# A change to a kernel

A Trainium2 kernel in raw Bass. Each change is traced through the code before it is run; then its result is given, and at the end why.

## The inputs

From the reference program:

~~~python
kernel_name = 'mk_flamingo_gated_d1_seqx_r4_1c551d'
~~~

The reference program's inputs, by name, type and shape:

~~~text
x: float32 [32, 128, 256]
ctx_768: float32 [32, 128, 192]
g_xattn: float32 [1]
g_ffn: float32 [1]
L0_xattn_Wq: float32 [256, 1024]
L0_xattn_Wk: float32 [192, 1024]
L0_xattn_Wv: float32 [192, 1024]
L0_xattn_Wo: float32 [1024, 256]
L0_xattn_bo: float32 [256]
L0_ffn_gate_w: float32 [8, 256]
L0_ffn_fc1_w: float32 [8, 1024, 256]
L0_ffn_fc1_b: float32 [8, 1, 1024]
L0_ffn_fc2_w: float32 [8, 1024, 256]
L0_ffn_fc2_b: float32 [8, 1, 256]
~~~

## The kernel

This version passes the check below. Parts that the changes do not touch are left out, as marked.

~~~python
import concourse.bass as bass
from concourse import mybir
from contextlib import ExitStack
P = 128
B, S, D, DE = 32, 128, 256, 192
HEADS, DH = 16, 64
INNER = HEADS * DH
E, H = 8, 1024
N = B * S
CAP = 2 * ((N + E - 1) // E)
EPS = 1e-5
SCALE = 1.0 / 8.0
GB = 4
NG = B // GB
TOK = GB * S
NP = HEADS // 2
DK = D // P
HALF = INNER // 2
R2 = DE - P
HK = H // P
EH = CAP // P
W = D + 2
BIG = 65536.0
V_AHEAD = 2
ROUND_UP = (20480 - 18464) // 4
LINE_UP = 64 // 4
def pass_gate(eng, sem):
    eng.sem_inc(sem, 1)
# ... lines 29 to 33 left out
        self.mask, self.before = sb(f"mask{tag}", [P, 2, nb + 1, E]), sb(f"before{tag}", [P, 2, nb + 1, E])
        self.place, self.loc = sb(f"place{tag}", [P, 3, nb, E]), sb(f"loc{tag}", [P, 3, nb])
        self.late, self.slot = sb(f"late{tag}", [P, 2, nb]), sb(f"slot{tag}", [P, 2, nb])
        self.slots = sb(f"slots{tag}", [P, 2, nb], u32)
class Steps:
    def __init__(self, eng, sem):
        self.eng, self.sem, self.base, self.n = eng, sem, 0, 0
    def mark(self, ins):
        ins.then_inc(self.sem, 1)
        self.n += 1
        return self.n
    def after(self, n=None):
        self.eng.wait_ge(self.sem, self.base + (self.n if n is None else n))
    def enter(self, base):
        self.base, self.n = base, 0
# ... lines 49 to 59 left out
def gated_block(nc, x, ctxT, g_x, g_f, wq, wk, wv, wo, bo, gateT, fc1T, fc1b, fc2, fc2b, out):
    f32 = mybir.dt.float32
    disp = nc.dram_tensor("disp", [E * CAP, W], f32, kind="Internal").ap()
# ... lines 63 to 65 left out
    with ExitStack() as keep:
        def sem(name):
            return keep.enter_context(nc.semaphore(name))
        fixed = keep.enter_context(nc.sbuf_tensor("fixed", [P, W + 2], f32))
        blank, tanh_g = fixed[:, 0:W], fixed[:, W:W + 2]
        taken = keep.enter_context(nc.sbuf_tensor("taken", [P, 2, 2, E], f32))
        ident = keep.enter_context(nc.sbuf_tensor("ident", [P, P], f32))
        first = keep.enter_context(nc.sbuf_tensor("first", [P, E, EH], f32))
        keep.enter_context(nc.sbuf_tensor("round_up", [P, ROUND_UP], f32))
        w1_raw = keep.enter_context(nc.sbuf_tensor("w1_raw", [P, DK, H], f32))
# ... lines 76 to 83 stand in the diff
        with ExitStack() as ctx:
            experts(nc, ctx, block, sem, out_rows, disp, fc1T, fc1b, fc2, fc2b, shared)
def keep_warm(nc, bank, lhsT, rhs, count):
    for _ in range(count):
        nc.tensor.matmul(bank[:, 0:rhs.shape[-1]], lhsT, rhs, start=True, stop=True)
def load_first_layer(sp, fc1T, e, w1_raw, done_sem):
    sp.dma_start(w1_raw[:, :, :], fc1T[bass.ds(e, 1), :, :].rearrange("o (k p) h -> p (o k) h", p=P)).then_inc(done_sem, 16)
def load_second_layer(sp, fc2, e, w2_raw, done_sem):
    sp.dma_start(w2_raw[:, :, :], fc2[bass.ds(e, 1), :, :].rearrange("o (k p) d -> p (o k) d", p=P)).then_inc(done_sem, 16)
def load_expert(sp, fc1T, fc2, e, w1_raw, w2_raw, done1, done2):
    load_first_layer(sp, fc1T, e, w1_raw, done1)
    load_second_layer(sp, fc2, e, w2_raw, done2)
def attention(nc, ctx, block, sem, x_v, out_v, disp, ctxT, g_x, g_f, wq, wk, wv, wo, bo, gateT, fc1T, fc2, shared):
    f32, f32r, i32, u32 = mybir.dt.float32, mybir.dt.float32r, mybir.dt.int32, mybir.dt.uint32
# ... lines 98 to 104 stand in the diff
    wv_h, wv_l, wv_d = (sb(n, [P, INNER], f32r) for n in ("wv_h", "wv_l", "wv_d"))
    wv_e = sb("wv_e", [P, INNER], f32r)
    v_sb = sb("v_sb", [P, 2, GB, HALF])
    xT_h, xT_l = sb("xT_h", [P, DK, TOK], f32r), sb("xT_l", [P, DK, TOK], f32r)
    c_h, c_l, c_d, c_t = ([sb(f"{n}{par}", [P, TOK], f32r) for par in range(2)] for n in ("c_h", "c_l", "c_d", "c_t"))
    c_raw = sb("c_raw", [P, 2, TOK])
    work = sb("work", [P, 2 * 1024])
    probs = [work[:, 0:1024].rearrange("p (s k) -> p s k", s=8), sb("probs_odd", [P, 2 * GB, P])]
    xn2T = work[:, 1024:2048].rearrange("p (k t) -> p k t", k=DK)
    rows = sb("rows", [P, 3, GB, D])
    xn, xr, x1 = (rows[:, n] for n in range(3))
    flat_rows = rows.rearrange("p a b d -> p a (b d)")
    q_sb, k_sb = sb("q_sb", [P, TOK]), [sb(f"k_sb{par}", [P, TOK]) for par in range(2)]
    pT = sb("pT", [P, 2, TOK])
    sb("line_up", [P, LINE_UP])
# ... lines 120 to 128 stand in the diff
    stats2, mv2, rstd2 = sb("stats2", [P, GB, 6]), sb("mv2", [P, GB, 2]), sb("rstd2", [P, GB])
    var1, var2, mhalf = sb("var1", [P, GB]), sb("var2", [P, GB]), sb("mhalf", [P, GB])
    shift1, shift2 = sb("shift1", [P, GB]), sb("shift2", [P, GB])
    minus_mean = sb("minus_mean", [P, GB])
# ... lines 133 to 137 left out
    halves = [Route(sb, f"_half{h}", GB // 2, u32) for h in range(2)]
    pair_sum = sb("pair_sum", [P, 2, E])
    token = sb("token", [P, GB])
    rank = sb("rank", [P, E, EH])
    lower_half = sb("lower_half", [P, 1])
    def ps(name):
        return ctx.enter_context(nc.psum_tensor(name, [P, TOK], f32))
    key_bank, value_bank, query_bank, out_bank = ps("key_bank"), ps("value_bank"), ps("query_bank"), ps("out_bank")
    score = [ps("score0"), ps("score1")]
    probT = [ps("probT0"), ps("probT1")]
    (
        s_consts, s_wo_in, s_c_in, s_x_in, s_xr_in, s_small_in, s_w_hi,
        s_w_lo, s_tanh, s_bias_o, s_blank, s_q_ready, s_k_ready, s_v_ready, s_s_ready, s_pt_ready,
        s_av_ready, s_o_ready, s_xt_ready, s_lg_ready, s_pr_ready, s_packed, s_f_ready, s_at_hi,
# ... lines 152 to 160 stand in the diff
        "av_ready", "o_ready", "xt_ready", "lg_ready", "pr_ready", "packed", "f_ready", "at_hi",
# ... lines 162 to 170 stand in the diff
        return {
            "O0": (s_o_done, 2 * g - 1), "O1": (s_o_done, 2 * g), "XA": (s_xa_done, g), "XB": (s_xb_done, g),
            "LT": (s_lt_done, g), "LX": (s_lg_done, g), "PR": (s_pr_done, g), "GC": (s_gc_done, 1),
# ... lines 174 to 178 left out
    def last_bank(b):
        return (query_bank, value_bank, score[0], score[1])[b]
# ... lines 181 to 183 left out
    def _(sp):
        def load_x(g, dst, done_sem):
            sp.dma_start(rows[:, dst], x_v[:, bass.ds(g * GB, GB), :]).then_inc(done_sem, 16)
        def load_ctx(g):
            cols = bass.ds(g * TOK, TOK)
            sp.dma_start(c_raw[:, 0, :], ctxT[0:P, cols]).then_inc(s_c_in, 16)
            sp.dma_start(c_raw[0:R2, 1, :], ctxT[P:DE, cols]).then_inc(s_c_in, 16)
            sp.dma_start(c_raw[R2:P, 1, :], ctxT[P:DE, cols]).then_inc(s_c_in, 16)
# ... lines 192 to 198 left out
        for half in range(2):
            cols = slice(half * HALF, (half + 1) * HALF)
            load_kv(wv, wv_raw[half], half, s_wv_in[half])
            if half == 0:
                sp.dma_start(w1_raw[:, :, 0:P], wq[:, 0:P].rearrange("(k p) n -> p k n", p=P)).then_inc(s_pair_in, 16)
                sp.dma_start(wk_raw[0][:, 0:P], wk[0:P, 0:P]).then_inc(s_pair_in, 16)
                sp.dma_start(wk_raw[0][0:R2, HALF:HALF + P], wk[P:DE, 0:P]).then_inc(s_pair_in, 16)
                sp.dma_start(wk_raw[0][R2:P, HALF:HALF + P], wk[P:DE, 0:P]).then_inc(s_pair_in, 16)
                pair_cols = slice(P, HALF)
                sp.dma_start(w1_raw[:, :, pair_cols], wq[:, pair_cols].rearrange("(k p) n -> p k n", p=P)).then_inc(s_wq_in[0], 16)
# ... lines 209 to 211 left out
            else:
                sp.dma_start(w1_raw[:, :, cols], wq[:, cols].rearrange("(k p) n -> p k n", p=P)).then_inc(s_wq_in[1], 16)
                load_kv(wk, wk_raw[1], 1, s_wk_in[1])
        for k, (src, n) in enumerate(((g_x, 0), (g_f, 1))):
            sp.dma_start(tanh_g[:, n:n + 1], src.rearrange("(o n) -> o n", o=1).to_broadcast([P, 1])).then_inc(s_small_in, 16)
        sp.dma_start(bias_o[:, :], bo.rearrange("(o n) -> o n", o=1).to_broadcast([P, D])).then_inc(s_small_in, 16)
        sp.dma_start(gate_sb[:, :, :], gateT.rearrange("(k p) e -> p k e", p=P)).then_inc(s_small_in, 16)
        sp.dma_start(w2_raw[:, :, :], wo.rearrange("(j p) n -> p j n", p=P)).then_inc(s_wo_in, 16)
        def iteration(g, nxt, has_prev):
            if nxt is not None:
                sp.wait_ge(s_f_ready, 2 * g + 2)
                load_x(nxt, 0, s_x_in)
            if g < NG - 2:
                sp.wait_ge(s_c_ready, g + 2)
# ... lines 226 to 231 left out
        def store(g, whole):
            sp.wait_ge(s_stats2, whole)
            sp.dma_start(out_v[:, bass.ds(g * GB, GB), :], x1).then_inc(s_x1_out, 16)
        sp.wait_ge(s_c_ready, 1)
# ... lines 236 to 238 left out
        sp.dma_start(disp.rearrange("(t p) w -> p t w", p=P),
                     blank[:, :].unsqueeze(1).to_broadcast([P, E * CAP // P, W])).then_inc(s_blank_out, 16)
        iteration(1, 2, True)
        sp.wait_ge(s_w_lo, 3)
        sp.wait_ge(s_w_rest, 4)
        load_expert(sp, fc1T, fc2, 0, w1_raw, w2_raw, s_e0_in, s_e0_in)
        for g in range(2, NG - 1):
            iteration(g, g + 1, True)
# ... lines 247 to 255 stand in the diff
    def _(pool):
        me = Steps(pool, s_pool_self)
        me.mark(nc.gpsimd.memset(ident[:, :], 0.0))
        me.mark(nc.gpsimd.memset(tri[:, :], 1.0))
        nc.gpsimd.memset(ones[:, :], 1.0)
        nc.gpsimd.memset(lower_half[:, :], 0.0)
        nc.gpsimd.memset(mhalf[:, :], -0.5)
        for r in (route, *halves):
            nc.gpsimd.memset(r.mask[:, :, :, :], 0.0)
            nc.gpsimd.memset(r.before[:, :, :, :], 0.0)
        me.mark(nc.gpsimd.memset(taken[:, :, :, :], 0.0))
        me.after()
        nc.gpsimd.affine_select(out=ident[:, :], in_=ident[:, :], compare_op=ALU.not_equal, fill=1.0, base=0,
                                pattern=[[-1, P]], channel_multiplier=1)
        nc.gpsimd.affine_select(out=tri[:, :], in_=tri[:, :], compare_op=ALU.is_gt, fill=0.0, base=0,
# ... lines 271 to 277 stand in the diff
        nc.gpsimd.memset(blank[:, D:D + 1], float(N))
        nc.gpsimd.memset(blank[:, D + 1:W], 0.0).then_inc(s_blank, 1)
        me.mark(nc.gpsimd.iota(token[:, :], pattern=[[P, GB]], base=-TOK, channel_multiplier=1,
                               allow_small_or_imprecise_dtypes=True))
        me.after()
        pool.sem_inc(s_consts, 1)
        def copy(out_, in_):
            return nc.gpsimd.tensor_scalar(out_, in_, 1.0, 0.0, ALU.mult, ALU.add)
# ... lines 286 to 291 left out
        def split_ctx(n):
# ... lines 293 to 301 left out
            nc.gpsimd.tensor_tensor(d[:, :], c_raw[:, 1, :], t[:, :].bitcast(f32), ALU.subtract).then_inc(s_c_ready, 1)
        rstd(mv1, var1, rstd1, s_stats1, 1, s_rstd1)
        pool.wait_ge(s_rstd1, 1)
        pool.wait_ge(s_minus_mean, 1)
        nc.gpsimd.tensor_tensor(shift1[:, :], minus_mean[:, :], rstd1[:, :], ALU.mult).then_inc(s_shift, 1)
        def split(pieces):
# ... lines 308 to 316 left out
            pool.sem_inc(s_w_rest, 1)
# ... lines 318 to 327 left out
        def add_bias(g):
# ... lines 329 to 332 left out
            last.then_inc(s_xr_ready, 1)
# ... lines 334 to 338 left out
        def row_ready(n):
            pool.wait_ge(s_xn2_ready, n)
            pool.wait_ge(s_gexp, n)
            pool.wait_ge(s_slot_ready, n)
            pool.wait_ge(s_packed, n)
# ... lines 344 to 348 left out
        def prepare(g):
            pool.wait_ge(s_disp_done, g)
            next_tokens()
            copy(packed[:, :, D], token[:, :]).then_inc(s_packed, 1)
            row_ready(g)
        def scatter_alone(g, j):
            for b in range(GB):
                pool.wait_ge(s_disp, 16 * (2 * GB * (g - 1) + GB * j + b))
                scatter(route.slots, packed, j, b)
        def scatter_last_but_one(g):
            for j in range(2):
                pool.wait_ge(s_disp, 16 * (2 * GB * (g - 1) + GB * j))
                for b in range(GB):
                    scatter(route.slots, packed, j, b)
        def dispatched(g):
            if isinstance(g, int) and g == 0:
                pool.wait_ge(s_blank_out, 16)
            else:
                pool.wait_ge(s_disp, 16 * 2 * GB * g)
            pool.sem_inc(s_disp_done, 1)
        def iteration(g, has_prev, has_next):
# ... lines 370 to 388 left out
            if g == NG - 1:
                add_bias(NG)
                prepare(g)
# ... lines 392 to 413 stand in the diff
        for g in range(NG):
            iteration(g, g > 0, g < NG - 1)
        finish()
    @block.tensor
    def _(pe):
        mm = nc.tensor.matmul
        pe.wait_ge(s_consts, 1)
        def query(u):
# ... lines 422 to 429 left out
            if u == NP // 2:
                pe.wait_ge(s_w_rest, 2)
# ... lines 432 to 436 left out
        def keys_main(i):
# ... lines 438 to 445 left out
            if i == NP // 2:
                pe.wait_ge(s_w_rest, 3)
            if j == 0:
                pe.wait_ge(s_c_ready, g + 1)
# ... lines 450 to 453 left out
        def keys_rest(i):
            g, j = divmod(i, NP)
            c = slice(j * P, (j + 1) * P)
            mm(key_bank[:, :], wk_e[0:R2, c], c_d[g % 2][0:R2, :], start=False, stop=True).then_inc(s_k_ready, 1)
        def values_main(bank, i):
# ... lines 459 to 461 left out
            if n == 0:
                pe.wait_ge(s_c_ready, g + 1)
            if i == GB:
                pe.wait_ge(s_w_rest, 1)
# ... lines 466 to 469 left out
        def values_rest(bank, i):
# ... lines 471 to 473 left out
            mm(bank[:, :], c_t[g % 2][R2:P, keys], wv_e[R2:P, cols], start=False, stop=True).then_inc(s_v_ready, 1)
        def front(bank, k):
            for b in range(GB):
                last = nc.tensor.transpose(bank[:, b * P:(b + 1) * P], xn[:, b, k * P:(k + 1) * P], ident[:, :])
            last.then_inc(s_f_ready, 1)
# ... lines 479 to 529 left out
        def misc(kind, bank, g):
# ... lines 531 to 546 left out
            elif kind == "LX":
                pe.wait_ge(s_lt_done, g)
                nc.tensor.transpose(bank[:, 0:P], logitsT[:, :], ident[:, :]).then_inc(s_lg_ready, 1)
            elif kind == "GC":
                pe.wait_ge(s_small_in, 64)
                mm(bank[:, 0:E], ones[:, :], gate_sb[:, 0, :], start=True, stop=False)
                mm(bank[:, 0:E], ones[:, :], gate_sb[:, 1, :], start=False, stop=True).then_inc(s_gc_ready, 1)
# ... lines 554 to 617 left out
        def wait_warm(bank, count):
            keep_warm(nc, bank, wk_h[:, 0:P], wk_h[:, 0:TOK], count)
        def finish():
            def transpose_x1(half):
                pe.wait_ge(s_o_done, 2 * NG - 1 + half)
                pe.wait_ge((s_pt_done0, s_pt_done1)[half], 8 * NG)
                for k in range(DK):
                    for b in range(2):
                        last = nc.tensor.transpose(probT[half][:, (2 * k + b) * P:(2 * k + b + 1) * P],
                                                   x1[:, 2 * half + b, k * P:(k + 1) * P], ident[:, :])
                last.then_inc(s_xt_ready, 1)
            def logits_half(half):
                pe.wait_ge(s_xa_done, NG + half)
                for b in (2 * half, 2 * half + 1):
                    for k in range(DK):
# ... lines 633 to 638 stand in the diff
            project_pairs((4,), (1,))
            pe.wait_ge(s_at_split, STEPS - 2)
            weigh_values(STEPS - 2)
            project_pairs((2, 3, 4), (0,))
# ... lines 643 to 646 left out
            project_pairs((0,), late)
            weigh_values(STEPS - 1)
            project_pairs((1, 2), late)
            project_pairs((7,), early)
            project_pairs((3, 4), late)
            transpose_x1(0)
# ... lines 653 to 673 stand in the diff
    @block.scalar
    def _(act):
        def high(out_, in_, scale=1.0):
            return nc.scalar.activation(out_, in_, ACT.Copy, scale=scale)
        act.wait_ge(s_c_in, 48)
        high(c_h[0][:, :], c_raw[:, 0, :]).then_inc(s_c0_hi, 1)
        act.wait_ge(s_consts, 1)
        high(c_t[0][:, :], c_raw[:, 1, :], lower_half[:, 0:1]).then_inc(s_c0_hi, 1)
        act.wait_ge(s_shift, 1)
# ... lines 683 to 685 left out
        act.wait_ge(s_pair_in, 64)
# ... lines 687 to 689 left out
        for k in range(DK):
            act.wait_ge(s_f_ready, k + 1)
            high(xT_h[:, k, :], (query_bank, out_bank)[k][:, :]).then_inc(s_f_hi, 1)
        act.wait_ge(s_wq_in[0], 16)
        high(wq_h[:, :, P:HALF], w1_raw[:, :, P:HALF]).then_inc(s_w_hi, 1)
# ... lines 695 to 697 left out
        for b, bank in enumerate((value_bank, key_bank)):
            act.wait_ge(s_v_ready, b + 1)
            high(v_sb[:, 0, b, :], bank[:, :]).then_inc(s_v_done, 1)
# ... lines 701 to 705 left out
        def gates():
            act.wait_ge(s_small_in, 64)
            nc.scalar.activation(tanh_g[:, :], tanh_g[:, :], ACT.Tanh).then_inc(s_tanh, 1)
# ... lines 709 to 718 left out
        def keys_out(i):
            act.wait_ge(s_k_ready, i + 1)
            high(k_sb[i % 2][:, :], key_bank[:, :]).then_inc(s_k_done, 1)
        def values_out(i):
# ... lines 723 to 726 left out
            high(v_sb[:, n // GB, n % GB, :], value_bank[:, :]).then_inc(s_v_done, 1)
        def step(u):
# ... lines 729 to 736 left out
            high(q_sb[:, :], query_bank[:, :], SCALE).then_inc(s_q_done, 1)
            if "XA" in kinds:
                act.wait_ge(s_xt_ready, 2 * g - 1)
                high(xn2T[:, 0, :], query_bank[:, :]).then_inc(s_xa_done, 1)
            if "LT" in kinds:
                act.wait_ge(s_lt_ready, g)
                high(logitsT[:, :], query_bank[:, 0:P]).then_inc(s_lt_done, 1)
            if "PR" in kinds:
                act.wait_ge(s_gdiff, g)
                act.wait_ge(s_disp_done, g)
                nc.scalar.activation(packed[:, :, D + 1], route.gdiff[:, :], ACT.Exp).then_inc(s_gexp, 1)
            if g > 0 and u % NP == NP - 1:
                normalise_x1((2, 3), packed[:, 2:4], s_shift2, g).then_inc(s_xn2_ready, 1)
            if "FA" in kinds:
                for k in range(DK):
                    act.wait_ge(s_f_ready, 2 * g + 3 + k)
                    high(xT_h[:, k, :], (query_bank, probT[1])[k][:, :]).then_inc(s_f_hi, 1)
# ... lines 754 to 763 left out
        def finish():
# ... lines 765 to 770 left out
            for k in range(DK):
                high(wq_h[:, k, :], w1_raw[:, k, :]).then_inc(s_e0_hi, 1)
            for half in range(2):
                act.wait_ge(s_xt_ready, 2 * (NG - 1) + 1 + half)
                high(xn2T[:, :, half * 2 * P:(half + 1) * 2 * P],
                     probT[half][:, :].rearrange("p (k t) -> p k t", k=DK)).then_inc(s_xa_done, 1)
# ... lines 777 to 782 stand in the diff
        for u in range(STEPS):
            step(u)
        finish()
    @block.vector
    def _(dve):
        me = Steps(dve, s_dve_self)
        V = nc.vector
        def low(out_, full, high_):
            return V.tensor_tensor(out_, full, high_.bitcast(f32), ALU.subtract)
        def row_stats(src, st, batches):
# ... lines 793 to 795 left out
        def stats(src, st, mv, out_sem):
            whole_stats(row_stats(src, st, range(GB)), st, mv, out_sem)
# ... lines 798 to 803 left out
        def normalise(dst, src, mv, r, out_sem, batches=range(GB)):
# ... lines 805 to 810 left out
        V.tensor_scalar(minus_mean[:, :], mv1[:, :, 0], -1.0, None, ALU.mult).then_inc(s_minus_mean, 1)
# ... lines 812 to 814 left out
        low(c_d[0][:, :], c_raw[:, 1, :], c_t[0][:, :]).then_inc(s_c_ready, 1)
# ... lines 816 to 821 left out
        low(wv_e[R2:P, 0:HALF], wv_raw[0][R2:P, HALF:INNER], wv_d[R2:P, 0:HALF]).then_inc(s_w_lo, 1)
# ... lines 823 to 825 left out
        low(wk_e[0:R2, 0:P], wk_raw[0][0:R2, HALF:HALF + P], wk_d[0:R2, 0:P]).then_inc(s_w_lo, 1)
        for k in range(DK):
            dve.wait_ge(s_f_hi, k + 1)
            low(xT_l[:, k, :], (query_bank, out_bank)[k][:, :], xT_h[:, k, :]).then_inc(s_f_split, 1)
        dve.wait_ge(s_w_hi, 2)
        low(wq_l[:, :, P:HALF], w1_raw[:, :, P:HALF], wq_h[:, :, P:HALF]).then_inc(s_w_lo, 1)
        dve.wait_ge(s_w_hi, 3)
        low(wk_l[:, P:HALF], wk_raw[0][:, P:HALF], wk_h[:, P:HALF])
        low(wk_e[0:R2, P:HALF], wk_raw[0][0:R2, HALF + P:INNER], wk_d[0:R2, P:HALF]).then_inc(s_w_lo, 1)
# ... lines 835 to 837 left out
        def route_masks(r, n):
# ... lines 839 to 849 left out
            V.tensor_tensor(r.mask[:, :, 0:r.nb, :], iota[:, 0:E].unsqueeze(1).unsqueeze(1).to_broadcast([P, 2, r.nb, E]),
                            r.choice[:, :, :].unsqueeze(3).to_broadcast([P, 2, r.nb, E]), ALU.is_equal).then_inc(s_mask_ready, 1)
            V.tensor_scalar(r.slot[:, 0, :], r.choice[:, 0, :], float(CAP), None, ALU.mult)
            V.tensor_scalar(r.slot[:, 1, :], r.choice[:, 1, :], float(CAP), float(CAP - 1), ALU.mult, ALU.add)
        def route_before(r, n):
# ... lines 855 to 863 left out
            dve.sem_inc(s_before, 1)
        def gate_logits(r, n, batches):
            dve.wait_ge(s_rstd2, n)
            V.scalar_tensor_tensor(out=shift2[:, batches], in0=mv2[:, batches, 0], scalar=-1.0, in1=rstd2[:, batches], op0=ALU.mult,
                                   op1=ALU.mult).then_inc(s_shift2, 1)
# ... lines 869 to 922 left out
        def step(u):
# ... lines 924 to 953 left out
            if u == 4:
                dve.wait_ge(s_tanh, 1)
                V.tensor_scalar(bias_o[:, :], bias_o[:, :], tanh_g[:, 0:1], None, ALU.mult).then_inc(s_bias_o, 1)
            if has_next and j == NP - 1:
                for k in range(DK):
                    dve.wait_ge(s_f_hi, 2 * g + 3 + k)
                    low(xT_l[:, k, :], (query_bank, probT[1])[k][:, :], xT_h[:, k, :]).then_inc(s_f_split, 1)
# ... lines 961 to 966 left out
            if has_prev and j == 3:
                dve.wait_ge(s_xt_ready, 2 * g)
                V.tensor_copy(xn2T[:, 1, :], out_bank[:, :]).then_inc(s_xb_done, 1)
# ... lines 970 to 979 left out
        def finish():
# ... lines 981 to 999 left out
            def choose_half(half):
                both = slice(2 * half, 2 * half + 2)
                route_logits(halves[half], NG + half, out_bank[:, 2 * half * E:(2 * half + 2) * E].rearrange("p (b e) -> p b e", b=2))
                route_masks(halves[half], NG + half)
                route_before(halves[half], NG + half)
                if half == 0:
                    residual_half(1)
                    dve.wait_ge(s_c_ready, NG)
# ... lines 1008 to 1013 stand in the diff
            residual_half(0)
            first_low(0)
            stats_half(0)
            choose_half(0)
# ... lines 1018 to 1032 stand in the diff
        finish()
def experts(nc, ctx, block, sem, out_rows, disp, fc1T, fc1b, fc2, fc2b, shared):
    f32, f32r, i32, u32 = mybir.dt.float32, mybir.dt.float32r, mybir.dt.int32, mybir.dt.uint32
# ... lines 1036 to 1042 stand in the diff
    rT_h, rT_l = sb("rT_h", [P, DK, TOK], f32r), sb("rT_l", [P, DK, TOK], f32r)
    hid = [sb(f"hid{n}", [P, TOK]) for n in range(2)]
# ... lines 1045 to 1051 stand in the diff
    b2 = [sb(f"b2_{n}", [P, D]) for n in range(2)]
    b1 = [sb(f"b1_{n}", [P, HK]) for n in range(2)]
    index = [sb(f"index{n}", [P, GB], u32) for n in range(2)]
    gate = [sb(f"gate{n}", [P, GB]) for n in range(2)]
    den, share = sb("den", [P, GB]), sb("share", [P, GB])
# ... lines 1057 to 1072 stand in the diff
    biases = [s_b_in0, s_b_in1]
    disp_v = disp.rearrange("(e s) w -> e s w", e=E)
    LOADS = 9
    def loads_of(n):
# ... lines 1077 to 1083 left out
    def _(sp):
        def load_bias(e, par):
            sp.dma_start(b1[par][:, :], fc1b[bass.ds(e, 1), :, :].rearrange("o p m -> p (o m)")).then_inc(biases[par], 16)
            sp.dma_start(b2[par][:, :], fc2b[bass.ds(e, 1), 0, :].to_broadcast([P, D])).then_inc(biases[par], 16)
        def step(e, nxt, par, first=False):
            if first:
                sp.wait_ge(s_e0_lo, 2)
                load_expert(sp, fc1T, fc2, nxt, w1_raw, w2_raw, s_w_in, s_w2_in)
            else:
                sp.wait_ge(s_w1_lo, e)
# ... lines 1094 to 1096 left out
            if not first:
                sp.wait_ge(s_shares_b2, 2 * e)
            load_bias(nxt, 1 - par)
            for half in range(2):
                n = 2 * e + half
                sp.wait_ge(s_meta, n + 1)
                if n > 0:
                    sp.wait_ge(s_turned, 2 * n)
                load_rows(nxt, half)
        def load_rows(e, half):
            src = disp_v[bass.ds(e, 1), half * TOK:(half + 1) * TOK, :]
            for k in range(DK):
                for q in range(P // SQ):
                    d = slice(k * P + q * SQ, k * P + (q + 1) * SQ)
# ... lines 1111 to 1119 stand in the diff
        for t in range(1, TURNS - 1):
            for i in range(EB):
                step(EB * t + i, EB * t + i + 1, i)
        step(E - 2, E - 1, 0)
        sp.wait_ge(s_w_in, 16 * (E - 1))
        sp.wait_ge(s_w2_in, 16 * (E - 1))
        for half in range(2):
            sp.wait_ge(biases[half], 32 * (E // 2))
# ... lines 1128 to 1130 left out
    def _(pool):
        def scatter(n, e, par, half):
# ... lines 1133 to 1135 left out
            for i in range(GB):
                pool.wait_ge(s_meta, n + 1)
                pool.wait_ge(s_eo_ready, GB * n + i + 1)
                pass_gate(pool, s_pool_gate)
                pool.indirect_dma_start(
# ... lines 1141 to 1143 left out
                    compute_op=ALU.add).then_inc(scatters[half], 16)
        def step(e, par):
            for half in range(2):
                scatter(2 * e + half, e, par, half)
# ... lines 1148 to 1150 left out
            for i in range(EB):
                step(EB * t + i, i)
        for done in scatters:
            pool.wait_ge(done, 16 * GB * E)
# ... lines 1155 to 1166 stand in the diff
            for k in range(DK):
                pe.wait_ge(s_rt_hi, k + 1)
                for m in range(2):
                    mm(up[m][:, :], w1_h[0][:, k, c[m]], rT_h[:, k, :], start=(k == 0), stop=False)
                    mm(up[m][:, :], w1_l[0][:, k, c[m]], rT_h[:, k, :], start=False, stop=False)
                pe.wait_ge(s_rt_split, k + 1)
                for m in range(2):
                    last = mm(up[m][:, :], w1_h[0][:, k, c[m]], rT_l[:, k, :], start=False, stop=(k == DK - 1))
                    if k == DK - 1:
                        last.then_inc(s_up_ready, 1)
        def group(n, e, par, half):
            if n == 0:
                first_up()
            for m in range(2 if n == 0 else 0, HK):
                if n > 0:
                    pe.wait_ge(s_hid, 8 * n + m - 1)
                elif m >= 4:
                    pe.wait_ge(s_hid, m - 3)
                if m == 0:
                    pe.wait_ge(s_rt_split, 2 * n + 2)
                    if isinstance(e, int) and e == 0:
                        pe.wait_ge(s_e0_lo, 2)
# ... lines 1189 to 1196 left out
                last.then_inc(s_up_ready, 1)
            for k, i in [(k, i) for tiles in (((0, 1), (2,), (3,)) if n < LAST else ((0,), (1,), (2,), (3,))) for k in range(HK) for i in tiles]:
                if i == 0:
                    pe.wait_ge(s_hid_split, 8 * n + k + 1)
                if k == 0 and not (isinstance(n, int) and n == 0):
                    pe.wait_ge(s_eo_ready, 4 * n - 3 + i)
                t = slice(i * P, (i + 1) * P)
                o = down[i][:, 0:D]
                if k == 0 and i == 0:
                    mm(down[0][:, 0:P // 2], hid_h[:, 0, t], w2_h[par][:, 0, 0:P // 2], start=True, stop=True)
                mm(o, hid_h[:, k, t], w2_h[par][:, k, :], start=(k == 0), stop=False)
                mm(o, hid_h[:, k, t], w2_l[par][:, k, :], start=False, stop=False)
# ... lines 1209 to 1218 stand in the diff
            for i in range(2 * EB):
                group(2 * EB * t + i, EB * t + i // 2, i // 2, i % 2)
    @block.scalar
    def _(act):
        def split_high(e, par):
            act.wait_ge(s_w_in, 16 * e)
            nc.scalar.activation(w1_h[par][:, :, :], w1_raw[:, :, :], ACT.Copy).then_inc(s_w_hi, 1)
            act.wait_ge(s_w2_in, 16 * e)
            nc.scalar.activation(w2_h[par][:, :, :], w2_raw[:, :, :], ACT.Copy).then_inc(s_w_hi, 1)
        def high_rows(n):
# ... lines 1229 to 1235 stand in the diff
                nc.scalar.activation(rT_h[:, k, :], src, ACT.Copy).then_inc(s_rt_hi, 1)
        def group(n, e, par, half):
            if half == 0:
                act.wait_ge(biases[par], 16 * (e - par) + 32)
            for m in range(HK):
                act.wait_ge(s_up_ready, 8 * n + m + 1)
                if not (isinstance(n, int) and n == 0 and m < 2):
                    act.wait_ge(s_hid_split, 8 * n + m - 1)
                nc.scalar.activation(hid[m % 2][:, :], up_bank(n, m)[:, :], ACT.Relu, bias=b1[par][:, m:m + 1]).then_inc(s_hid, 1)
# ... lines 1245 to 1248 left out
            act.wait_ge(s_meta, n + 1)
            if n > 0:
                act.wait_ge(s_eo_ready, GB * n)
            for i in range(GB):
                last = nc.scalar.activation(shares_b2[:, i, :], b2[par][:, :], ACT.Copy, scale=gate[half][:, i:i + 1])
            last.then_inc(s_shares_b2, 1)
# ... lines 1255 to 1260 left out
    @block.vector
    def _(dve):
        me = Steps(dve, s_dve_self)
# ... lines 1264 to 1273 stand in the diff
            i = me.mark(V.tensor_scalar(den[:, :], weight, 1.0, None, ALU.add))
            i = me.mark(V.tensor_tensor(share[:, :], weight, first[:, bass.ds(e, 1), half * GB:(half + 1) * GB].rearrange(
                "p o h -> p (o h)"), ALU.max))
            me.after(i)
            i = me.mark(V.reciprocal(den[:, :], den[:, :]))
            me.after(i)
            V.scalar_tensor_tensor(out=gate[half][:, :], in0=share[:, :], scalar=tanh_g[:, 1:2], in1=den[:, :],
                                   op0=ALU.mult, op1=ALU.mult).then_inc(s_meta, 1)
        def turn_rows(n):
            dve.wait_ge(rows_in[n % 2], loads_of(n))
            for k in range(DK):
                V.transpose(turned[:, k, :], blocks[n % 2][:, k, :]).then_inc(s_turned, 1)
# ... lines 1286 to 1292 stand in the diff
            V.tensor_tensor(w1_l[par][:, :, :], w1_raw[:, :, :], w1_h[par][:, :, :].bitcast(f32), ALU.subtract).then_inc(s_w1_lo, 1)
        def split_second_layer(e, par):
            dve.wait_ge(s_w_hi, 2 * e)
# ... lines 1296 to 1310 stand in the diff
            if e < E - 1:
                (split_first_layer, split_second_layer)[half](e + 1, 1 - par)
            dve.wait_ge(s_shares_b2, n + 1)
            for i in range(GB):
                dve.wait_ge(s_down_ready, 4 * n + i + 1)
# ... lines 1316 to 1321 stand in the diff
            for i in range(2 * EB):
                group(2 * EB * t + i, EB * t + i // 2, i // 2, i % 2)
def kernel(**inputs):
# ... lines 1325 to 1349 left out
~~~

## The check

Each version is built for the chip and then run in the instruction-level simulator with its race detector on. The run must end, and the outputs must be finite and agree with the reference within bounds. A version can fail by a data race, a semaphore race, a deadlock, NaN or inf, wrong values, a read of memory that it has not written, or a refusal by the build. The simulator fills memory that was never written with NaN and refuses most reads of bytes that still belong to an earlier tile.

## Change 1, to the kernel above

~~~diff
--- before.py
+++ after.py
@@ -76,8 +76,8 @@
         w2_raw = keep.enter_context(nc.sbuf_tensor("w2_raw", [P, HK, D], f32))
         w1_split = [keep.enter_context(nc.sbuf_tensor(f"w1_split{n}", [P, DK, H], mybir.dt.float32r)) for n in range(2)]
         w2_split = [keep.enter_context(nc.sbuf_tensor(f"w2_split{n}", [P, HK, D], mybir.dt.float32r)) for n in range(2)]
-        s_e0_lo = sem("e0_lo")
-        shared = (s_e0_lo, first, blank, taken, tanh_g, ident, w1_raw, w2_raw, w1_split, w2_split)
+        s_e0_lo, s_rt_ready, s_disp_done = sem("e0_lo"), sem("rt_ready"), sem("disp_done")
+        shared = (s_e0_lo, s_rt_ready, s_disp_done, first, blank, taken, tanh_g, ident, w1_raw, w2_raw, w1_split, w2_split)
         block = keep.enter_context(nc.Block())
         with ExitStack() as ctx:
             attention(nc, ctx, block, sem, x_v, out_v, disp, ctxT, g_x, g_f, wq, wk, wv, wo, bo, gateT, fc1T, fc2, shared)
@@ -98,7 +98,7 @@
     ALU, ACT, AX = mybir.AluOpType, mybir.ActivationFunctionType, mybir.AxisListType.X
     def sb(name, shape, dt=f32):
         return ctx.enter_context(nc.sbuf_tensor(name, shape, dt))
-    s_e0_lo, first, blank, taken, tanh_g, ident, w1_raw, w2_raw, w1_split, w2_split = shared
+    s_e0_lo, s_rt_ready, s_disp_done, first, blank, taken, tanh_g, ident, w1_raw, w2_raw, w1_split, w2_split = shared
     (wq_h, wq_l), (wo_h, wo_l) = w1_split, w2_split
     wk_h, wk_l, wk_d = (sb(n, [P, INNER], f32r) for n in ("wk_h", "wk_l", "wk_d"))
     wk_e = sb("wk_e", [P, INNER], f32r)
@@ -120,9 +120,11 @@
     aT_h, aT_l = sb("aT_h", [P, NP, TOK], f32r), sb("aT_l", [P, NP, TOK], f32r)
     packed = sb("packed", [P, GB, W])
     flat_packed = packed.rearrange("p b w -> p (b w)")
-    packed_last = [c_raw.rearrange("p a t -> p (a t)")[:, 0:2 * W].rearrange("p (b w) -> p b w", b=2), packed[:, 0:2, :]]
+    packed_last = [packed[:, 2:4, :], packed[:, 0:2, :]]
+    hot = v_sb[:, 0]
     wv_raw, wk_raw = [work[:, 0:INNER], flat_rows[:, 1]], [flat_rows[:, 2], flat_packed[:, 0:INNER]]
-    tri, ones, iota = (sb(n, [P, P]) for n in ("tri", "ones", "iota"))
+    tri, ones, iota = sb("tri", [P, P]), sb("ones", [P, P]), sb("iota", [P, TOK])
+    place_first, nearest = sb("place_first", [P, 2, GB // 2]), sb("nearest", [P, GB])
     bias_o = sb("bias_o", [P, D])
     gate_sb = sb("gate_sb", [P, DK, E])
     stats1, mv1, rstd1 = sb("stats1", [P, GB, 6]), sb("mv1", [P, GB, 2]), sb("rstd1", [P, GB])
@@ -152,9 +154,9 @@
         s_f_hi, s_q_done, s_k_done, s_v_done, s_pt_done0, s_pt_done1, s_at_split, s_f_split, s_negmax,
         s_exp, s_p_ready, s_o_done, s_xa_done, s_xb_done, s_lg_done, s_pr_done, s_first_done, s_stats1,
         s_rstd1, s_xn_ready, s_stats2, s_rstd2, s_xn2_ready, s_mask_ready, s_gdiff, s_gexp,
-        s_slot_ready, s_blank_out, s_disp, s_disp_done, s_c_ready, s_xr_ready, s_x1_out, s_w_rest,
+        s_slot_ready, s_blank_out, s_disp, s_c_ready, s_xr_ready, s_x1_out, s_w_rest,
         s_dve_self, s_pool_self, s_dve_gate, s_pool_gate, s_e0_in, s_c0_hi, s_e0_hi, s_gc_ready, s_gc_done,
-        s_shift, s_shift2, s_before, s_lt_ready, s_lt_done, s_second, s_minus_mean, s_pair_in, s_beat,
+        s_shift, s_shift2, s_before, s_lt_ready, s_lt_done, s_second, s_minus_mean, s_pair_in, s_early_in, s_hot,
     ) = (sem("a_" + name) for name in (
         "consts", "wo_in", "c_in", "x_in", "xr_in", "small_in", "w_hi",
         "w_lo", "tanh", "bias_o", "blank", "q_ready", "k_ready", "v_ready", "s_ready", "pt_ready",
@@ -162,9 +164,9 @@
         "f_hi", "q_done", "k_done", "v_done", "pt_done0", "pt_done1", "at_split", "f_split", "negmax",
         "exp", "p_ready", "o_done", "xa_done", "xb_done", "lg_done", "pr_done", "first_done", "stats1",
         "rstd1", "xn_ready", "stats2", "rstd2", "xn2_ready", "mask_ready", "gdiff", "gexp",
-        "slot_ready", "blank_out", "disp", "disp_done", "c_ready", "xr_ready", "x1_out", "w_rest",
+        "slot_ready", "blank_out", "disp", "c_ready", "xr_ready", "x1_out", "w_rest",
         "dve_self", "pool_self", "dve_gate", "pool_gate", "e0_in", "c0_hi", "e0_hi", "gc_ready", "gc_done",
-        "shift", "shift2", "before", "lt_ready", "lt_done", "second", "minus_mean", "pair_in", "beat",
+        "shift", "shift2", "before", "lt_ready", "lt_done", "second", "minus_mean", "pair_in", "early_in", "hot",
     ))
     s_wv_in, s_wq_in, s_wk_in = ([sem(f"a_{n}_in{half}") for half in range(2)] for n in ("wv", "wq", "wk"))
     def misc_done(kind, g):
@@ -247,9 +249,11 @@
         iteration(NG - 1, None, True)
         sp.wait_ge(s_o_done, 2 * NG - 2)
         load_x(NG - 1, 1, s_xr_in)
+        sp.wait_ge(s_f_ready, 2 * NG)
+        sp.wait_ge(s_disp_done, NG)
+        sp.dma_start(xn, disp[0:TOK, 0:D].rearrange("(i p) d -> p i d", p=P)).then_inc(s_early_in, 16)
         store(NG - 1, NG + 1)
         sp.wait_ge(s_x1_out, 16 * NG)
-        sp.wait_ge(s_disp_done, NG + 1)
         sp.wait_ge(s_x_in, 16 * NG)
         sp.wait_ge(s_c_in, 48 * NG)
     @block.gpsimd
@@ -271,7 +275,7 @@
                                 pattern=[[1, P]], channel_multiplier=-1)
         nc.gpsimd.affine_select(out=lower_half[:, :], in_=lower_half[:, :], compare_op=ALU.is_ge, fill=1.0, base=R2 - 1,
                                 pattern=[[0, 1]], channel_multiplier=-1)
-        nc.gpsimd.iota(iota[:, :], pattern=[[1, P]], base=0, channel_multiplier=0, allow_small_or_imprecise_dtypes=True)
+        nc.gpsimd.iota(iota[:, :], pattern=[[1, TOK]], base=0, channel_multiplier=0, allow_small_or_imprecise_dtypes=True)
         nc.gpsimd.iota(rank[:, :, :], pattern=[[0, E], [P, EH]], base=0, channel_multiplier=1,
                        allow_small_or_imprecise_dtypes=True)
         nc.gpsimd.memset(blank[:, 0:D], 0.0)
@@ -392,22 +396,22 @@
                 scatter_last_but_one(g)
         def finish():
             next_tokens()
-            copy(packed_last[0][:, :, D], token[:, 0:2]).then_inc(s_packed, 1)
             rstd(mv2, var2, rstd2, s_stats2, NG, s_rstd2, slice(0, 2))
             dispatched(NG - 1)
+            copy(packed_last[0][:, :, D], token[:, 0:2]).then_inc(s_packed, 1)
             copy(packed_last[1][:, :, D], token[:, 2:4]).then_inc(s_packed, 1)
             for h in range(2):
                 row_ready(NG + h)
+                if h == 0:
+                    pool.wait_ge(s_early_in, 16)
                 for b in range(2):
                     scatter(halves[h].slots, packed_last[h], 1, b, s_second if h == 0 else s_disp)
-                pool.sem_inc(s_beat, 1)
                 if h == 0:
                     rstd(mv2, var2, rstd2, s_stats2, NG + 1, s_rstd2, slice(2, 4))
                 else:
                     pool.wait_ge(s_second, 32)
                 for b in range(2):
                     scatter(halves[h].slots, packed_last[h], 0, b)
-                pool.sem_inc(s_beat, 1)
             pool.wait_ge(s_disp, 16 * (2 * GB * NG - 2))
             pool.sem_inc(s_disp_done, 1)
         pool.wait_ge(s_consts, 1)
@@ -633,6 +637,15 @@
                         last = mm(out_bank[:, b * E:(b + 1) * E], xn2T[:, k, b * P:(b + 1) * P], gate_sb[:, k, :],
                                   start=(k == 0), stop=(k == DK - 1))
                 last.then_inc(s_lg_ready, 1)
+            first_bank = (query_bank, probT[0])
+            def known_rows(k):
+                pe.wait_ge(s_early_in, 16)
+                for i in range(GB):
+                    mm(first_bank[k][:, i * P:(i + 1) * P], xn[:, i, k * P:(k + 1) * P], ident[:, :], start=False, stop=False)
+            def place_rows(b, k):
+                pe.wait_ge(s_hot, b + 1)
+                return mm(first_bank[k][:, :], packed_last[b // 2][:, b % 2, k * P:(k + 1) * P], hot[:, b, :],
+                          start=(b == 0), stop=(b == GB - 1))
             early, late = (0, 1), (2, 3)
             transpose_probs(STEPS - 2)
             project_pairs((0, 1), (0,))
@@ -653,21 +666,26 @@
             project_pairs((5,), late)
             logits_half(0)
             project_pairs((6, 7), late)
-            wait_warm(query_bank, 2)
+            wait_warm(value_bank, 2)
             ranks(key_bank, halves[0], NG)
-            wait_warm(query_bank, 8)
+            wait_warm(value_bank, 8)
             transpose_x1(1)
-            wait_warm(query_bank, 3)
+            wait_warm(value_bank, 3)
             logits_half(1)
-            wait_warm(query_bank, 5)
+            pe.wait_ge(s_xn2_ready, NG)
+            place_rows(0, 0)
+            known_rows(0)
             pe.wait_ge(s_pr_done, NG)
             ranks(key_bank, halves[1], NG + 1)
-            wait_warm(query_bank, 6)
-            for i, count in ((2, 8), (3, 9), (4, 14)):
-                pe.wait_ge(s_beat, i)
-                wait_warm(query_bank, count)
-            pe.wait_ge(s_disp_done, NG + 1)
-            wait_warm(query_bank, 13)
+            place_rows(0, 1)
+            for k in range(DK):
+                place_rows(1, k)
+            pe.wait_ge(s_xn2_ready, NG + 1)
+            for k in range(DK):
+                if k == 1:
+                    known_rows(1)
+                place_rows(2, k)
+                place_rows(3, k).then_inc(s_rt_ready, 1)
         for u in range(STEPS):
             step(u)
         finish()
@@ -777,6 +795,8 @@
                 if half == 1:
                     act.wait_ge(s_o_ready, 2 * NG)
                     high(wo_h[:, :, :], w2_raw[:, :, :]).then_inc(s_e0_hi, 1)
+                if half == 0:
+                    act.wait_ge(s_disp_done, NG)
                 normalise_x1((2 * half, 2 * half + 1), packed_last[half], s_shift2, NG + half).then_inc(s_xn2_ready, 1)
                 act.wait_ge(s_gdiff, NG + half)
                 nc.scalar.activation(packed_last[half][:, :, D + 1], halves[half].gdiff[:, :], ACT.Exp).then_inc(s_gexp, 1)
@@ -1008,6 +1028,15 @@
                 else:
                     dve.wait_ge(s_disp_done, NG)
                 gate_logits(halves[half], NG + half, both)
+            def place_in_first(half):
+                r = halves[half]
+                i = me.mark(V.tensor_tensor(place_first[:, :, :], r.slot[:, :, :], r.late[:, :, :], ALU.add))
+                me.after(i)
+                i = me.mark(V.tensor_tensor(nearest[:, 2 * half:2 * half + 2], place_first[:, 0, :], place_first[:, 1, :], ALU.min))
+                me.after(i)
+            def one_hots(half):
+                for b in (2 * half, 2 * half + 1):
+                    V.tensor_scalar(hot[:, b, :], iota[:, :], nearest[:, b:b + 1], None, ALU.is_equal).then_inc(s_hot, 1)
             def first_low(k):
                 dve.wait_ge(s_e0_hi, k + 1)
                 return low(wq_l[:, k, :], w1_raw[:, k, :], wq_h[:, k, :])
@@ -1018,15 +1047,17 @@
             route_counts(halves[0], NG, key_bank)
             route_slots(halves[0], NG, 0)
             stats_half(1)
+            place_in_first(0)
+            one_hots(0)
             choose_half(1)
             route_counts(halves[1], NG + 1, key_bank)
             route_slots(halves[1], NG + 1, 0)
+            place_in_first(1)
+            one_hots(1)
             V.tensor_tensor(first[:, :, :], rank[:, :, :],
                             taken[:, (NG + 1) % 2, 0, :].unsqueeze(2).to_broadcast([P, E, EH]), ALU.is_lt).then_inc(s_first_done, 1)
-            dve.wait_ge(s_disp_done, NG + 1)
             first_low(1).then_inc(s_e0_lo, 1)
             dve.wait_ge(s_e0_hi, 3)
-            low(wo_l[:, :, :], w2_raw[:, :, :], wo_h[:, :, :]).then_inc(s_e0_lo, 1)
             dve.wait_ge(s_first_done, 1)
         for u in range(STEPS):
             step(u)
@@ -1036,7 +1067,7 @@
     ALU, ACT, AX = mybir.AluOpType, mybir.ActivationFunctionType, mybir.AxisListType.X
     def sb(name, shape, dt=f32):
         return ctx.enter_context(nc.sbuf_tensor(name, shape, dt))
-    s_e0_lo, first, blank, taken, tanh_g, ident, w1_raw, w2_raw, w1_split, w2_split = shared
+    s_e0_lo, s_rt_ready, s_disp_done, first, blank, taken, tanh_g, ident, w1_raw, w2_raw, w1_split, w2_split = shared
     w1_h, w1_l = [w1_split[0], sb("w1_h1", [P, DK, H], f32r)], [w1_split[1], sb("w1_l1", [P, DK, H], f32r)]
     w2_h, w2_l = [w2_split[0], sb("w2_h1", [P, HK, D], f32r)], [w2_split[1], sb("w2_l1", [P, HK, D], f32r)]
     eo = [sb(f"eo_{n}", [P, GB, D]) for n in range(2)]
@@ -1045,7 +1076,7 @@
     sb("line_up_hid", [P, LINE_UP])
     hid_h, hid_l = sb("hid_h", [P, HK, TOK], f32r), sb("hid_l", [P, HK, TOK], f32r)
     shares_b2 = sb("shares_b2", [P, GB, D])
-    first_rows = sb("first_rows", [P, GB, W])
+    sb("line_up_blocks", [P, GB, W])
     blocks = [sb(f"blocks_{n}", [P, DK, TOK]) for n in range(2)]
     turned = sb("turned", [P, DK, TOK])
     tags = [sb(f"tags_{n}", [P, GB, W - D]) for n in range(2)]
@@ -1057,16 +1088,17 @@
     def ps(name):
         return ctx.enter_context(nc.psum_tensor(name, [P, TOK], f32))
     up = [ps("up0"), ps("up1")]
-    rT = [ps("rT0"), ps("rT1")]
+    rows_bank, _ = ps("rows_bank"), ps("spare_bank")
     down = [ps(f"down{n}") for n in range(GB)]
+    first_rT = (rows_bank, down[2])
     (
         s_w_in, s_w_hi, s_w_lo, s_b_in0, s_b_in1, s_rows0, s_rows1,
-        s_rt_ready, s_rt_hi, s_rt_split, s_up_ready, s_hid, s_hid_hi, s_hid_split, s_down_ready, s_shares_b2,
-        s_eo_ready, s_scatter0, s_scatter1, s_meta, s_dve_self, s_pool_gate, s_first_rows, s_turned, s_w1_lo, s_w2_in,
+        s_rt_hi, s_rt_split, s_up_ready, s_hid, s_hid_hi, s_hid_split, s_down_ready, s_shares_b2,
+        s_eo_ready, s_scatter0, s_scatter1, s_meta, s_dve_self, s_pool_gate, s_first_tags, s_turned, s_w1_lo, s_w2_in,
     ) = (sem("e_" + name) for name in (
         "w_in", "w_hi", "w_lo", "b_in0", "b_in1", "rows0", "rows1",
-        "rt_ready", "rt_hi", "rt_split", "up_ready", "hid", "hid_hi", "hid_split", "down_ready", "shares_b2",
-        "eo_ready", "scatter0", "scatter1", "meta", "dve_self", "pool_gate", "first_rows", "turned", "w1_lo", "w2_in",
+        "rt_hi", "rt_split", "up_ready", "hid", "hid_hi", "hid_split", "down_ready", "shares_b2",
+        "eo_ready", "scatter0", "scatter1", "meta", "dve_self", "pool_gate", "first_tags", "turned", "w1_lo", "w2_in",
     ))
     rows_in = [s_rows0, s_rows1]
     scatters = [s_scatter0, s_scatter1]
@@ -1111,9 +1143,9 @@
                     sp.dma_start(blocks[half][q * SQ:(q + 1) * SQ, k, :].rearrange("s (t d) -> s t d", d=SQ),
                                  src[:, :, d].rearrange("o (t s) d -> s (o t) d", s=SQ)).then_inc(rows_in[half], 16)
             sp.dma_start(tags[half][:, :, :], src[:, :, D:W].rearrange("o (i p) w -> p (o i) w", p=P)).then_inc(rows_in[half], 16)
-        sp.dma_start(first_rows[:, :, :], disp[0:TOK, :].rearrange("(i p) w -> p i w", p=P)).then_inc(s_first_rows, 16)
         load_bias(0, 0)
-        sp.wait_ge(s_first_rows, 16)
+        sp.wait_ge(s_disp_done, NG + 1)
+        sp.dma_start(tags[0][:, :, :], disp[0:TOK, D:W].rearrange("(i p) w -> p i w", p=P)).then_inc(s_first_tags, 16)
         load_rows(0, 1)
         step(0, 1, 0, True)
         step(1, 2, 1)
@@ -1155,12 +1187,6 @@
     @block.tensor
     def _(pe):
         mm = nc.tensor.matmul
-        def transpose_first():
-            pe.wait_ge(s_first_rows, 16)
-            for k in range(DK):
-                for b in range(GB):
-                    last = nc.tensor.transpose(rT[k][:, b * P:(b + 1) * P], first_rows[:, b, k * P:(k + 1) * P], ident[:, :])
-                last.then_inc(s_rt_ready, 1)
         def first_up():
             c = [slice(m * P, (m + 1) * P) for m in range(2)]
             pe.wait_ge(s_e0_lo, 1)
@@ -1209,10 +1235,6 @@
                 last = mm(o, hid_l[:, k, t], w2_h[par][:, k, :], start=False, stop=(k == HK - 1))
                 if k == HK - 1:
                     last.then_inc(s_down_ready, 1)
-        def wait_warm(count):
-            keep_warm(nc, down[0], w1_h[0][:, 0, 0:P], w1_h[0][:, 0, 0:TOK], count)
-        transpose_first()
-        wait_warm(2)
         for n in range(2 * EB):
             group(n, n // 2, n // 2, n % 2)
         for t in range(1, TURNS):
@@ -1229,7 +1251,7 @@
             for k in range(DK):
                 if n == 0:
                     act.wait_ge(s_rt_ready, k + 1)
-                    src = rT[k][:, :]
+                    src = first_rT[k][:, :]
                 else:
                     act.wait_ge(s_turned, 2 * n - 1 + k)
                     src = turned[:, k, :]
@@ -1264,10 +1286,10 @@
         V = nc.vector
         def meta(n, e, half):
             if n == 0:
-                dve.wait_ge(s_first_rows, 16)
+                dve.wait_ge(s_first_tags, 16)
             if not (isinstance(e, int) and e == 0):
                 dve.wait_ge(scatters[half], 16 * GB * e)
-            tag = first_rows[:, :, D:W] if n == 0 else tags[half][:, :, :]
+            tag = tags[half][:, :, :]
             weight = tag[:, :, 1]
             me.enter(3 * n)
             V.tensor_copy(index[half][:, :], tag[:, :, 0])
@@ -1286,7 +1308,7 @@
         def low_rows(n):
             for k in range(DK):
                 dve.wait_ge(s_rt_hi, 2 * n + k + 1)
-                src = rT[k][:, :] if n == 0 else turned[:, k, :]
+                src = first_rT[k][:, :] if n == 0 else turned[:, k, :]
                 V.tensor_tensor(rT_l[:, k, :], src, rT_h[:, k, :].bitcast(f32), ALU.subtract).then_inc(s_rt_split, 1)
         def split_first_layer(e, par):
             dve.wait_ge(s_w_hi, 2 * e - 1)
@@ -1296,15 +1318,16 @@
             V.tensor_tensor(w2_l[par][:, :, :], w2_raw[:, :, :], w2_h[par][:, :, :].bitcast(f32),
                             ALU.subtract).then_inc(s_w_lo, 1)
         def group(n, e, par, half):
-            if half == 0:
-                dve.wait_ge(biases[par], 16 * (e - par) + 32)
-            meta(n, e, half)
+            if n > 0:
+                meta(n, e, half)
             for m in range(HK):
                 dve.wait_ge(s_hid, 8 * n + m + 1)
                 V.tensor_copy(hid_h[:, m, :], hid[m % 2][:, :]).then_inc(s_hid_hi, 1)
                 dve.wait_ge(s_hid_hi, 8 * n + m + 1)
                 V.tensor_tensor(hid_l[:, m, :], hid[m % 2][:, :], hid_h[:, m, :].bitcast(f32),
                                 ALU.subtract).then_inc(s_hid_split, 1)
+            if n == 0:
+                meta(n, e, half)
             if n < LAST:
                 turn_rows(n + 1)
                 low_rows(n + 1)
@@ -1316,6 +1339,7 @@
                 V.scalar_tensor_tensor(out=eo[half][:, i, :], in0=down[i][:, 0:D], scalar=gate[half][:, i:i + 1],
                                        in1=shares_b2[:, i, :], op0=ALU.mult, op1=ALU.add).then_inc(s_eo_ready, 1)
         low_rows(0)
+        V.tensor_tensor(w2_l[0][:, :, :], w2_raw[:, :, :], w2_h[0][:, :, :].bitcast(f32), ALU.subtract).then_inc(s_e0_lo, 1)
         for n in range(2 * EB):
             group(n, n // 2, n // 2, n % 2)
         for t in range(1, TURNS):
~~~

### Trace

1. Hunks in order.
 - `keep`: `s_rt_ready` and `s_disp_done` become shared semaphores.
 - Attention: `packed_last[0]` moves from `c_raw` to `packed[:, 2:4, :]`; `hot = v_sb[:, 0]`; `iota` widens to [P, 512]; `place_first` and `nearest` are new.
 - Semaphores: `beat` goes; `early_in` and `hot` come.
 - SP: reads `disp[0:TOK, 0:D]` into `xn` at `s_disp_done` NG, and drops its NG+1 wait there.
 - Pool: the token copy moves after `dispatched`; a wait on `s_early_in` is added.
 - PE: `place_rows` and `known_rows` write `query_bank` and `probT[0]`; warm-ups move to `value_bank`.
 - ACT: waits for `s_disp_done` NG before half 0.
 - DVE: one-hots are added; the low part of `w2` moves to the expert phase.
 - Experts: `first_rows` becomes padding, `first_rT = (rows_bank, down[2])`, `tags[0]` serves n = 0, `meta(0)` moves after the hidden loop, and the DVE bias wait goes.

2. PSUM names. Attention allocates key 0, value 1, query 2, out 3, score 4 and 5, probT 6 and 7. Experts allocate up 0 and 1, `rows_bank` 2, spare 3, down 4 to 7. So `rows_bank` is the bank of `query_bank`, and `down[2]` is the bank of `probT[0]`. The bytes read under the new names were written by PE under the old ones, each 2 KiB wide. Each context takes eight whole banks in listed order, so the addresses agree. These are plain PSUM tensors with no tile release between them. Whether the simulator objects to a read under another name is not settled by a printed line; the bytes themselves are written.

3. Is `value_bank` free for warm-ups? `last_bank` gives query and value to batches 0 and 1, both drained by `residual_half(0)`. `transpose_x1(0)` has waited for `s_o_done` 2*NG-1 before the first `wait_warm(value_bank, 2)`. That wait also frees `query_bank` for `place_rows(0, 0)`. `probT[0]` was last read by ACT into `xn2T`; `logits_half(0)` waits `s_xa_done` NG. Both banks are free.

4. Accumulation. For k = 0: `place_rows(0, 0)` has `start=True` over 512 columns, then four `known_rows` matmuls of 128 columns with `start=False`, then b = 1, 2, 3. For k = 1: b = 0, b = 1, known, b = 2, b = 3. The Trainium skill's PSUM page says a matmul with the first flag clears the bank's written bits and sets those it writes, so all later ones add. `ranks` runs between them but in `key_bank`. Operands are fp32: stationary [128, 128], moving at most 512. Legal.

5. Does the sum equal expert 0's first 512 rows? `xn` holds the rows after groups 0 to 6, with zeros from `blank` elsewhere. The last group's tokens enter by one-hot at `nearest`. A second choice starts from `choice*CAP + CAP-1`; with E separate ranges of 1024, the smaller of two places is the one in expert 0 if there is one, and values of 512 or more match no column. `route_slots` is left out, so `slot + late` being the final place is not visible.

6. Order of the early read. `dispatched(0..7)` makes eight increments, so NG means all 56 earlier scatters landed. Pool then waits `s_early_in` 16 before its first scatter of the last group. `xn` was last read by the front transposes; `s_f_ready` 2*NG covers that. The read cannot meet a later scatter.

7. `packed_last[0]` now shares `packed` with the previous group's scatters. Pool's copy comes after `dispatched(NG - 1)`, and ACT's write after `s_disp_done` NG. PE reads it after `s_xn2_ready` NG, and the second half after NG+1. The count fits: NG-1 from steps, then two from `finish`.

8. Is `hot` free? `v_sb[:, 0]` serves pairs 0 to 3; the last `weigh_values` calls concern pairs 6 and 7. DVE writes after `residual_half`, which follows PE's last projections. `one_hots` increments four times, and `place_rows(b, k)` waits b+1. In `place_in_first`, each dependent pair has `me.after(i)`. Whether a left-out function re-bases `me` with a fixed number is not printed.

9. SBUF overlays, offsets from the end of `keep`. Attention: `v_sb` 32768, `xT_h` 49152, `c_raw` 73728, `work` 77824, `rows` 90112 (`xn` to 94208, `x1` 98304 to 102400), `q_sb` 102400, `k_sb` 104448, `pT` 108544, aT 112704, `packed` 145472. Experts: `eo` 32768, `rT_h` 40960, `hid` 49152, `hid_h` 53312, `hid_l` 69696, `shares_b2` 86080 to 90176, padding 90176 to 94304, `blocks_0` 94304, `blocks_1` 98400 to 102496, `turned` 102496, tags 106592, biases just after.
 - `eo` covers `hot`; it is written only after `s_down_ready`, hence after PE's last `place_rows`.
 - `rT_h` covers `v_sb[:, 1]`, long finished; `packed` is covered by nothing.
 - `shares_b2` ends 64 bytes into `xn`; ACT writes it after `s_meta` 1, and `meta(0)` now follows all eight hidden tiles. Closed.
 - `blocks_1` covers `x1`; SP has waited `s_x1_out` 16*NG and `s_disp_done` NG+1, which follows ACT's normalising and PE's logits.
 - `load_bias(0, 0)` now goes out before NG+1, onto `k_sb` and `pT`. SP's `store` waited `s_stats2` NG+1, after `residual_half(1)` and so after PE's last reads there.

10. Expert waits. `s_e0_lo` reaches 1 at `first_low(1)` and 2 after `low_rows(0)`; the `w2_raw` load waits for 2. DVE keeps `s_e0_hi` 3, so `w2_h[0]` is written before it is subtracted. `wo_l` is free since ACT waited `s_o_ready` 2*NG.

11. Moving `meta(0)`. ACT waits `s_meta` 1 only after its hidden loop; SP waits it before refilling `tags[0]`; Pool waits it too. The first hidden loop on PE and ACT needs `s_up_ready`, `s_e0_lo`, and ACT the biases; none needs `meta`. `turn_rows(1)` follows it as before. DVE never reads `b1` or `b2`, so the dropped bias wait guards nothing of its own.

12. Cycles through the tail. PE at `place_rows(0, 0)` needs `one_hots(0)`, which needs `stats_half(1)` and `ranks` of half 0, both earlier. `choose_half(1)` needs `logits_half(1)`, also earlier on PE. `s_early_in` needs Pool's `dispatched` and SP past its `xr` load. ACT's new wait needs the same Pool increment, which follows `rstd` on `s_stats2` NG. No cycle appears.

13. Space. `iota` grows 1536 bytes and two tiny tensors come in. `ROUND_UP` puts `w1_raw` at 20480 if the scratch lies first; `keep` then ends at 69632 and `packed` at 219232, leaving 10144 of 229376. Printed tensors after it take about 5 KB plus the routes; lines 29 to 33 and 133 to 137 are left out, so the total cannot be formed. It looks near 9.3 KB: tight, not shown over.

14. Leftover names: `rT`, `first_rows` and `s_beat` have no printed use left; `up_bank` is left out. If its extra banks for n = 0 include `down[2]`, PE has waited `s_rt_split` 2 in `first_up`, so the rows there are consumed.

15. Weighing. No printed line gives a fault. The riskiest access is the cross-phase read of `first_rT`, closed by `place_rows(3, k).then_inc(s_rt_ready, 1)` with ACT's `act.wait_ge(s_rt_ready, k + 1)` and the matching bank order. What remains is the space total and unseen route lines. The forecast is a pass.

Verdict before the run: it passes the check (chance of passing: 75 in 100).

### Result

The version read memory that it had not written, or went out of bounds.

~~~text
RuntimeError: Attempt to read data for psum tensor rows_bank (id: 11) accessed memory that's potentially conflicting with
  - query_bank (line 146, 
~~~

## Trying a fix

The message concerns a read of `rows_bank` (id 11) that meets bytes recorded for `query_bank`, allocated at line 146; the rest is cut. Attention's third bank and experts' third bank are the same bytes. The change has PE write them as `query_bank` in `place_rows` and `known_rows`, and ACT read them as `first_rT[0]`. The check tracks the allocation, so the matching address that trace step 2 relied on does not help. `first_rT[1]`, which is `down[2]`, has the same slip against `probT[0]`. The repair must give writer and reader one tensor each. Allocating only those two in `keep` would move the other banks; allocating all eight there, in the old order, keeps every address and mends both reads.

~~~diff
--- before.py
+++ after.py
@@ -78,5 +78,6 @@
         w2_split = [keep.enter_context(nc.sbuf_tensor(f"w2_split{n}", [P, HK, D], mybir.dt.float32r)) for n in range(2)]
         s_e0_lo, s_rt_ready, s_disp_done = sem("e0_lo"), sem("rt_ready"), sem("disp_done")
-        shared = (s_e0_lo, s_rt_ready, s_disp_done, first, blank, taken, tanh_g, ident, w1_raw, w2_raw, w1_split, w2_split)
+        psum_banks = [keep.enter_context(nc.psum_tensor(f"bank{n}", [P, TOK], f32)) for n in range(8)]
+        shared = (s_e0_lo, s_rt_ready, s_disp_done, first, blank, taken, tanh_g, ident, w1_raw, w2_raw, w1_split, w2_split, psum_banks)
         block = keep.enter_context(nc.Block())
         with ExitStack() as ctx:
@@ -99,5 +100,5 @@
     def sb(name, shape, dt=f32):
         return ctx.enter_context(nc.sbuf_tensor(name, shape, dt))
-    s_e0_lo, s_rt_ready, s_disp_done, first, blank, taken, tanh_g, ident, w1_raw, w2_raw, w1_split, w2_split = shared
+    s_e0_lo, s_rt_ready, s_disp_done, first, blank, taken, tanh_g, ident, w1_raw, w2_raw, w1_split, w2_split, psum_banks = shared
     (wq_h, wq_l), (wo_h, wo_l) = w1_split, w2_split
     wk_h, wk_l, wk_d = (sb(n, [P, INNER], f32r) for n in ("wk_h", "wk_l", "wk_d"))
@@ -143,9 +144,6 @@
     rank = sb("rank", [P, E, EH])
     lower_half = sb("lower_half", [P, 1])
-    def ps(name):
-        return ctx.enter_context(nc.psum_tensor(name, [P, TOK], f32))
-    key_bank, value_bank, query_bank, out_bank = ps("key_bank"), ps("value_bank"), ps("query_bank"), ps("out_bank")
-    score = [ps("score0"), ps("score1")]
-    probT = [ps("probT0"), ps("probT1")]
+    key_bank, value_bank, query_bank, out_bank = psum_banks[0:4]
+    score, probT = psum_banks[4:6], psum_banks[6:8]
     (
         s_consts, s_wo_in, s_c_in, s_x_in, s_xr_in, s_small_in, s_w_hi,
@@ -1068,5 +1066,5 @@
     def sb(name, shape, dt=f32):
         return ctx.enter_context(nc.sbuf_tensor(name, shape, dt))
-    s_e0_lo, s_rt_ready, s_disp_done, first, blank, taken, tanh_g, ident, w1_raw, w2_raw, w1_split, w2_split = shared
+    s_e0_lo, s_rt_ready, s_disp_done, first, blank, taken, tanh_g, ident, w1_raw, w2_raw, w1_split, w2_split, psum_banks = shared
     w1_h, w1_l = [w1_split[0], sb("w1_h1", [P, DK, H], f32r)], [w1_split[1], sb("w1_l1", [P, DK, H], f32r)]
     w2_h, w2_l = [w2_split[0], sb("w2_h1", [P, HK, D], f32r)], [w2_split[1], sb("w2_l1", [P, HK, D], f32r)]
@@ -1086,9 +1084,5 @@
     gate = [sb(f"gate{n}", [P, GB]) for n in range(2)]
     den, share = sb("den", [P, GB]), sb("share", [P, GB])
-    def ps(name):
-        return ctx.enter_context(nc.psum_tensor(name, [P, TOK], f32))
-    up = [ps("up0"), ps("up1")]
-    rows_bank, _ = ps("rows_bank"), ps("spare_bank")
-    down = [ps(f"down{n}") for n in range(GB)]
+    up, rows_bank, down = psum_banks[0:2], psum_banks[2], psum_banks[4:8]
     first_rT = (rows_bank, down[2])
     (
~~~

Writes and reads of the first rows now name the same two tensors, in banks 2 and 6, so the conflict has no second name left. Eight banks of 2 KiB fill PSUM exactly as before, and SBUF is unchanged. The risk is a fault in the later expert code that the refusal hid: the one-hot places rest on left-out route lines, and `up_bank` is left out. The printed waits cover the reuse, so a pass is likely. Chance of passing: 80 in 100.

The patched version passed the check.

The run confirms that the refused read is gone and that nothing it hid fails the check; the patched version was not run on a chip. The eight banks keep their order, and no wait, increment or arithmetic changes, so the patch only quiets the check while the program does the same as before. It keeps the whole change and gives up only separate bank names per phase. The hunks were not tested apart. What `up_bank` does stays unseen.

## Why change 1 failed

The rule comes from the printed check, which "refuses most reads of bytes that still belong to an earlier tile". In the kernel before the change, `transpose_first` wrote `rT` in the expert context, and the expert phase read it there, so writer and reader were one tensor.

On a chip the old bytes would likely be right: the overlap is the same bank, the increment sits on `place_rows(3, k)`, and the Trainium skill's tensor-engine page has matmuls complete in program order. No chip run shows this.

The trace in hindsight. Step 2 reached the deciding place and let it go: "Whether the simulator objects to a read under another name is not settled by a printed line". The check printed above the diff gives the warning, since it refuses "most reads of bytes that still belong to an earlier tile". Step 2 set that aside because these are "plain PSUM tensors with no tile release between them"; the run shows that the refusal reaches them too.

Looking for a writer in the expert context would have shown it: the added lines contain only the allocation of `rows_bank` and its use in `first_rT`, while the change removes `transpose_first`, the writer of `rT`. The bank arithmetic in step 2 holds, and that is exactly why the read conflicts.

Step 15 repeats the slip: it picks the cross-phase read of `first_rT` as the riskiest access, then closes it with `s_rt_ready` and bank order. Those give ordering and address, not ownership.

To carry over. When a change hands PSUM or SBUF data from one allocation context to the next, check that the reading tensor is the very one written; equal addresses and a correct semaphore do not satisfy a checker that tracks which tensor owns the bytes.
